# A change to a kernel

A Trainium2 kernel in raw Bass. Each change is traced through the code before it is run; then its result is given, and at the end why.

## The inputs

From the reference program:

~~~python
kernel_name = 'mk_xattn_ffn_d1_seqx_r4_17b2b6'
~~~

The reference program's inputs, by name, type and shape:

~~~text
x: float32 [1, 2048, 256]
ctx_1024: float32 [1, 1601, 256]
L0_xattn_w1: float32 [256, 1024]
L0_xattn_b1: float32 [1024]
L0_xattn_w2: float32 [1024, 256]
L0_xattn_b2: float32 [256]
L0_xattn_g1: float32 [256]
L0_xattn_beta1: float32 [256]
L0_xattn_g2: float32 [256]
L0_xattn_beta2: float32 [256]
L0_xattn_g3: float32 [256]
L0_xattn_beta3: float32 [256]
L0_ffn_wg: float32 [8, 256]
L0_ffn_w1: float32 [8, 512, 256]
L0_ffn_w3: float32 [8, 512, 256]
L0_ffn_w2: float32 [8, 256, 512]
~~~

## The kernel

This version passes the check below. Parts that the changes do not touch are left out, as marked.

~~~python
import numpy as np
import concourse.bass as bass
from concourse import mybir
from contextlib import ExitStack
F32, F16, U32, I32 = mybir.dt.float32, mybir.dt.float16, mybir.dt.uint32, mybir.dt.int32
ALU = mybir.AluOpType
ACT = mybir.ActivationFunctionType
X = mybir.AxisListType.X
P = 128
S, D = 2048, 256
L = 1601
DFF = 1024
NE, NI = 8, 512
TOP = 2
NT = S // P
# ... lines 16 to 20 left out
CH = 4 * P
TB = 4
NB = NT // TB
def full_tiles(blocks):
    return -(-(blocks * TB * TOP * P - NE * (P - 1)) // P)
PHASES = ((NB - 2, 0, full_tiles(NB - 2)),
# ... lines 27 to 35 left out
NJ = (TOP * S + NE * (P - 1)) // P
# ... lines 37 to 39 left out
RING, AHEAD, BEHIND = 4, 6, 3
SPARE = 4
def xattn_ffn_moe(nc, x, z, zT, w1, w2, wgT, we, b1, rows, out):
    with ExitStack() as ctx:
        def sb(name, shape, dt=F32):
            return ctx.enter_context(nc.sbuf_tensor(name, shape, dt))
        def sem(name):
            return ctx.enter_context(nc.semaphore(name))
# ... lines 48 to 63 left out
        vec = sb("vec", [P, 5, D])
# ... lines 65 to 81 left out
        xin = sb("xin", [P, 2, TB, D])
# ... lines 83 to 117 left out
        nrm = sb("nrm", [P, 2, D])
# ... lines 119 to 143 left out
        vals = sb("vals", [P, 3, NT, TOP], F16)
# ... lines 145 to 151 left out
        def inside(buf, at, shape, dt=F32):
            n = int(np.prod(shape[1:]))
            v = buf[:].rearrange("p a b -> p (a b)")[:, at:at + n].bitcast(dt)
            names = " ".join("abc"[:len(shape) - 1])
            return v.rearrange(f"p ({names}) -> p {names}", **{k: d for k, d in zip("abc", shape[1:])})
        lg = inside(u, 0, [P, TB, NE])
        top = inside(u, 32, [P, TB, 8])
        topi = inside(u, 64, [P, TB, 8], U32)
# ... lines 160 to 169 stand in the diff
        rgate = inside(qst, 5 * NJ, [P, NJ])
        differ = inside(qst, 6 * NJ, [P, NJ])
        before = inside(qst, 7 * NJ, [P, NJ], U32)
        tkey = inside(qst, 8 * NJ, [P, NJ])
        N2 = PHASES[2][2] - PHASES[2][1]
        padi = inside(qst, 9 * NJ, [P, 24])
        padded = inside(qst, 9 * NJ + 24, [P, N2])
        gf = inside(qst, 9 * NJ + 48, [P, TB, TOP])
        slotf = inside(qst, 9 * NJ + 56, [P, TB, TOP])
        sloti = inside(qst, 9 * NJ + 64, [P, TB, TOP], U32)
        rowi = inside(qst, 9 * NJ + 72, [P, TB, TOP], U32)
        bsum = inside(qst, 9 * NJ + 80, [P, NE])
        keys = inside(qst, 9 * NJ + 89, [P, NT, TOP])
        flat16 = qst[:].rearrange("p a b -> p (a b)").bitcast(F16)
        run = flat16[:, 18 * NJ + 242:18 * NJ + 242 + NB * NE].rearrange("p (j e) -> p j e", e=NE)
        places = flat16[:, 18 * NJ + 274:18 * NJ + 274 + NT * TOP].rearrange("p (t c) -> p t c", c=TOP)
# ... lines 186 to 197 left out
        ps = [ctx.enter_context(nc.psum_tensor(f"ps{n}", [P, CH], F32)) for n in range(8)]
        C_CH = -(-L // CH)
# ... lines 200 to 216 left out
        sm = {n: sem(n) for n in names}
# ... lines 218 to 252 left out
        def wait(eng, name, n):
            eng.wait_ge(sm[name], n)
# ... lines 255 to 268 left out
        def split_lo(dve, piece, g, q):
            dve.wait_ge(sm["st_hi"], g + 1)
            nc.vector.scalar_tensor_tensor(piece[3], piece[1](q), piece[4], piece[2], ALU.mult,
                                           ALU.subtract).then_inc(sm["st_lo"], 1)
# ... lines 273 to 320 left out
        def rest_lo(dve, m):
            piece = expert_piece(rest[m])
            wait(dve, "st_hi", G_FF + m + 1)
            nc.vector.scalar_tensor_tensor(piece[3], rest_place(m)[0], piece[4], piece[2], ALU.mult,
                                           ALU.subtract).then_inc(sm["st_lo"], 1)
# ... lines 326 to 330 left out
        AFTER = {5: 0, 9: 1, 13: 2, NT - 1: 3}
        AFTER_OF = {u: i for i, u in AFTER.items()}
        FIRST = {5: 0, 9: 1, 13: 2}
# ... lines 334 to 359 left out
        SELF_PIECES.update({s: 2 - s % 2 for s in range(25, 33)})
        SELF_PIECES.update({s: 1 for s in range(33, NG)})
        assert sum(SELF_PIECES.values()) == N_SELF
# ... lines 363 to 371 stand in the diff
            if t < 2:
                return psQ[t][:, P:P + D]
            return psT[0][:, :D] if t == 2 else psO[t % 2][:, D:]
        def psU(f):
            return ps[(f + 1) % 3]
        def spare(n):
            return 2 - 2 * (n % 2)
        def h_bank(j, half):
            return ps[3] if j < NB - 1 else ps[spare(H_AT) + half]
# ... lines 381 to 389 stand in the diff
        def last_bank(a):
            return ps[2 - 2 * ((NJ - 1) % 2) + a][:].bitcast(F16)[:, :CH]
        def x_bank(s):
            return psT[s % 2][:, D:].bitcast(F16)
        block = ctx.enter_context(nc.Block())
        def store_x1(sp, j):
            wait(sp, "n_x1", j + 1)
# ... lines 397 to 403 left out
        def _(sp):
            def load_x(b, name):
                sp.dma_start(xin[:, b % 2], x[b * TB * P:(b + 1) * TB * P, :].rearrange("(m p) d -> p m d", p=P)
# ... lines 407 to 416 left out
            sp.dma_start(vec[:].rearrange("p a d -> p (a d)"), rows[:5 * D].partition_broadcast(P)).then_inc(sm["vec_in"], 16)
# ... lines 418 to 425 left out
            def turn(t, p):
                a, b = TURNS[p]
                q = t % 2
                sp.wait_ge(sm["c_lo"], C_CH * t + (p + 1 if p < 2 else C_CH))
# ... lines 430 to 464 left out
            def act_turn(n):
# ... lines 466 to 468 left out
                wait(sp, "e_alo", n + 1)
# ... lines 470 to 474 left out
                rest_load(sp, m)
            store_x1(sp, 2)
            store_h(sp, 2)
# ... lines 478 to 484 stand in the diff
            wait(sp, "e_add0", 16 * ((NJ + 1) // 2))
            wait(sp, "e_add1", 16 * (NJ // 2))
        @block.gpsimd
        def _(pool):
# ... lines 489 to 511 left out
            def l0_vlo(b):
                wait(pool, "l0_vhi", b + 1)
                g.tensor_tensor(yvl[:, b * TB:(b + 1) * TB, :], y[:, b * TB:(b + 1) * TB, :],
                                yvh[:, b * TB:(b + 1) * TB, :D], ALU.subtract).then_inc(sm["l0_vlo"], 1)
# ... lines 516 to 537 left out
            def bc(row, n=TB):
                return vec[:, row, :].unsqueeze(1).broadcast_to([P, n, D])
# ... lines 540 to 542 left out
            def ln_affine(pre, i, q, row):
                pool.wait_ge(sm[pre + "rstd"], i + 1)
                g.tensor_scalar(nrm[:, q, :], u[:, q, :], mv[:, q, 0:1], rstd[:, q, :], ALU.subtract,
                                ALU.mult).then_inc(sm[pre + "nrm"], 1)
                pool.wait_ge(sm[pre + "nrm"], i + 1)
                g.tensor_tensor(nrm[:, q, :], nrm[:, q, :], vec[:, row, :], ALU.mult).then_inc(sm[pre + "gam"], 1)
                pool.wait_ge(sm[pre + "gam"], i + 1)
                g.tensor_tensor(y[:, i, :], nrm[:, q, :], vec[:, row + 1, :], ALU.add).then_inc(sm[pre + "y"], 1)
# ... lines 551 to 553 left out
            def s_affine(j):
                b = y[:, j * TB:(j + 1) * TB, :]
                wait(pool, "s_nrm", TB * (j + 1))
                g.tensor_tensor(b, b, bc(0), ALU.mult).then_inc(sm["s_gam"], 1)
                wait(pool, "s_gam", j + 1)
                g.tensor_tensor(b, b, bc(1), ALU.add).then_inc(sm["s_y"], 1)
# ... lines 560 to 570 left out
            wait(pool, "fill_out", 16 * 2 * SPARE)
            s_rstd(NB - 1)
            s_affine(NB - 1)
            def blk(j):
# ... lines 575 to 598 stand in the diff
                if j:
                    wait(pool, "r_logit", j)
                for m in range(TB):
                    g.tensor_scalar(h4[:, m, :], blk(j)[:, m, :], mv4[:, m, 0:1], rstd4[:, m:m + 1],
                                    ALU.subtract, ALU.mult).then_inc(sm["m_h"], 1)
            for i in range(NT):
                if i == 1:
                    wait(pool, "vec_in", 32)
                if i - 3 in FIRST and i != NT - 1:
                    h_norm(FIRST[i - 3])
# ... lines 609 to 622 stand in the diff
                return PHASES[p][0] * TB * P if p < 2 else S + SPARE * P
            def gather(n):
                if n >= RING:
                    wait(pool, "e_xtr", n - RING + 1)
                p = phase_of(n)
                wait(pool, "h_out", 16 * PHASES[p][0])
                wait(pool, "x1_out", 16 * min(NB - 1, PHASES[p][0]))
                wait(pool, "r_list", p + 1)
                g.indirect_dma_start(xg[:, n % RING, :], None, hrow[:rows_of(p), :],
                                     bass.IndirectOffsetOnAxis(ridx[:, n:n + 1], 0)).then_inc(sm[f"e_x{n % RING}"], 16)
            def add(n):
                p = phase_of(n)
                wait(pool, "x1_out", 16 * PHASES[p][0])
                if n in (1, 2) or n == PHASES[p][1] > 0:
                    wait(pool, f"e_add{1 - n % 2}", 16 * ((n - 1) // 2 + 1))
                elif n:
# ... lines 639 to 642 left out
                    g.tensor_tensor(gap[:, n:n + 1], expo[:, 0:1], expo[:, 0:1], ALU.mult)
                if 2 <= n < NJ - 1:
                    wait(pool, f"e_add{n % 2}", 16 * (n // 2))
# ... lines 646 to 661 stand in the diff
        def _(act_):
            a = nc.scalar
            def copy(o, i):
                return a.activation(o, i, ACT.Copy)
            def l0_his(b):
                for k in range(KD):
                    wait(act_, "l0_tr", KD * b + k + 1)
                    copy(yT[:, 0, k, b * TB:(b + 1) * TB, :],
                         ps[2 + k][:].rearrange("p (m t) -> p m t", m=TB)).then_inc(sm["l0_hi"], 1)
                copy(yvh[:, b * TB:(b + 1) * TB, :D], y[:, b * TB:(b + 1) * TB, :]).then_inc(sm["l0_vhi"], 1)
            def c_exps(t, c):
                q, w = t % 2, CW[c]
                act_.wait_ge(sm["c_bias"], t + 1)
                a.activation(row_cols(q, 0, c), ps[c][:, :w], ACT.Exp, bias=nbias[:, q, :], scale=SM)
                a.activation(ps[c][:, :w], ps[c][:, :w], ACT.Exp, bias=nbias[:, q, :], scale=SM,
# ... lines 677 to 680 left out
            def s_exps(s):
                w = width_of(GROUPS[s][1])
                wait(act_, "s_scores", s + 1)
                a.activation(p16[:, s % 4, 0, :w], ps[s % 2][:, :w], ACT.Exp, bias=shift[:], scale=SM).then_inc(sm["s_exp"], 1)
                a.activation(ps[s % 2][:, :w], ps[s % 2][:, :w], ACT.Exp, bias=shift[:], scale=SM).then_inc(sm["s_exp"], 1)
# ... lines 686 to 729 left out
            def h_copy(j, n):
                wait(act_, "h_tr", 2 * j + n + 1)
                copy(hT[:, 2 * n:2 * n + 2].rearrange("p m a k c -> p (m a k c)"),
                     h_bank(j, n)[:].bitcast(F16)).then_inc(sm["h_cp"], 1)
            def gates(j):
                wait(act_, "r_dl", j + 1)
                a.activation(ex[:], dl[:], ACT.Exp).then_inc(sm["r_exp"], 1)
            def rest_his(m):
                if m == 0:
                    act_.wait_ge(sm["c_scores"], C_CH * NT)
# ... lines 740 to 742 left out
            def ffn(u):
                j = UNITS[u][0]
                for f in range(KF):
                    relu(u, f)
                    if u in (1, 2) and f in (2, 3):
# ... lines 748 to 758 stand in the diff
            wait(act_, "b1_in", 16)
            for i in range(NT):
                if i not in AFTER:
# ... lines 762 to 766 left out
                else:
                    c_exps(i + 1, 0)
                    y_hi(u)
                    for c in range(1, C_CH):
# ... lines 771 to 774 left out
                        h_hi(u - 1)
                ffn(u)
                if not last:
# ... lines 778 to 784 stand in the diff
            def silu(n, q):
                act_.wait_ge(sm["e_up"], n + 1)
                a.activation(sil[:, q, :], ps[2 * q][:], ACT.Silu, scale=1.0 / WS).then_inc(sm["e_sil"], 1)
            def act_hi(n, s):
# ... lines 789 to 791 left out
                copy(arow[:, s, 0, :], ps[2 * (s % 2) + 1][:]).then_inc(sm["e_ahi"], 1)
# ... lines 793 to 795 left out
                    x_copy(n + 1, 1 - s % 2)
                act_hi(n, s)
            x_copy(0, 0)
# ... lines 799 to 804 stand in the diff
                    h_copy(NB - 1, 0)
                    h_copy(NB - 1, 1)
                x_copy(n + 1, 1 - n % 2)
                act_hi(n, n % RING)
                if n == H_AT - 1:
                    h_hi(NB - 1)
                if n == LOGITS_AT:
                    gates(NB - 1)
            for n in range(E_LOOP, NJ):
# ... lines 814 to 818 left out
        def _(pe):
# ... lines 820 to 848 left out
            def c_scores(t_, cs, first=False):
# ... lines 850 to 852 left out
                for c in cs:
                    if not first and t_ - 2 in FIRST:
# ... lines 855 to 857 left out
                        elif u:
                            wait(pe, "r_rk", u)
                            if u > 1:
                                wait(pe, "r_used", u - 1)
                    if first:
                        wait(pe, "s_lo", NG - 1 + c if c < 2 else 1)
                    else:
                        pe.wait_ge(sm["c_lo"], C_CH * (t_ - 1) + c + 1)
# ... lines 866 to 919 left out
            def c_pv(i):
# ... lines 921 to 927 left out
                if i - 1 in FIRST:
                    wait(pe, "n_u", TB * (FIRST[i - 1] + 1))
# ... lines 930 to 956 left out
            def up(u, f):
# ... lines 958 to 960 left out
                if u < 4 and f < 3:
                    pe.wait_ge(sm["c_lo"], C_CH * min(AFTER_OF[u] + 1, NT - 1) + (f + 1) % 3 + 1)
# ... lines 963 to 986 left out
            def h_trans(j, half):
                wait(pe, "m_hlo", j + 1)
                if j < NB - 1:
                    pe.wait_ge(sm["c_lo"], C_CH * min(AFTER_OF[j + 1] + 2, NT))
                if half and j < NB - 1:
                    wait(pe, "h_cp", 2 * j + 1)
                for m in range(2):
                    for a in range(2):
                        for k in range(KD):
                            c = (m * 2 * KD + a * KD + k) * P
                            r = t.transpose(h_bank(j, half)[:].bitcast(F16)[:, c:c + P],
                                            hs[:, 2 * half + m, a, k * P:(k + 1) * P], ident16[:])
                r.then_inc(sm["h_tr"], 1)
            def logits(j):
                wait(pe, "h_cp", 2 * (j + 1))
                for m in range(TB):
                    for k in range(KD):
                        r = mm3(lg_cols(j)[:, m * NE:(m + 1) * NE], lambda a: hT[:, m, a, k, :],
                                lambda b: wgs[:, b, k, :], k == 0, k == KD - 1)
                r.then_inc(sm["r_logit"], 1)
            def ranks(j):
                wait(pe, "consts", 23)
                wait(pe, "r_cho", j + 1)
                if j:
                    wait(pe, "r_run", j)
                for m in range(TB):
                    n = j * TB + m
                    o = rk_cols(j)[:, m * NE:(m + 1) * NE]
                    r = t.matmul(o, tri[:], cho[:, n, :], start=True, stop=n == 0)
                    for b in range(m):
                        r = t.matmul(o, ones[:], cho[:, j * TB + b, :], start=False, stop=j == 0 and b == m - 1)
                    if j:
                        r = t.matmul(o, ones[:], run[:, j - 1, :], start=False, stop=True)
                r.then_inc(sm["r_rank"], 1)
            def counts(p):
                wait(pe, "r_run", PHASES[p][0])
                t.matmul(count_cols(p), ones[:], run[:, PHASES[p][0] - 1, :], start=True,
                         stop=True).then_inc(sm["r_count"], 1)
            def make_lists(p):
                wait(pe, "r_made", p + 1)
                n = TB * TOP
                for k in range(pairs_of(p)):
                    r = t.matmul(list_cols(p), hot_rows(k // n)[:, k % n, :],
                                 spread(p)[:, k].rearrange("p a n -> p (a n)"),
                                 start=k == 0, stop=k == pairs_of(p) - 1)
                r.then_inc(sm["r_listed"], 1)
# ... lines 1033 to 1088 left out
            def e_ups(n, q):
                at = expert[n]
                pe.wait_ge(sm["e_xcp"], n + 1)
                if not (isinstance(n, int) and n < 2):
                    pe.wait_ge(sm["e_alo"], n - 1)
# ... lines 1094 to 1120 left out
            c_pv(NT - 1)
            up(3, 5)
            down(3, 2, i)
# ... lines 1124 to 1131 stand in the diff
            y_trans(4, i)
            down(3, 7, i)
# ... lines 1134 to 1170 stand in the diff
                if banks:
                    banks()
                e_ups(n, q)
                if between:
                    wait(pe, "e_alo", n)
# ... lines 1176 to 1180 left out
            def h_pair(j):
                h_trans(j, 0)
                h_trans(j, 1)
            def routed(j):
                ranks(j)
                counts(j - (NB - 3))
            def routing_read(j):
# ... lines 1188 to 1194 stand in the diff
                read[at] = lambda p=p: wait(pe, "r_list", p + 1)
            for n in range(2, E_LOOP):
                e_step(n, n % RING, True, work.get(n), read.get(n - 1))
            for n in range(E_LOOP, NJ):
                e_step(n, n % RING, n + 1 < NJ)
            def last_turn():
                for a, done in enumerate(("e_ahi", "e_alo")):
# ... lines 1202 to 1211 left out
        def _(dve):
            v = nc.vector
            links = [0]
            def link(ins):
                links[0] += 1
                ins.then_inc(sm["chain"], 1)
                dve.wait_ge(sm["chain"], links[0])
            def normalise(pre, src, q, i):
                dve.wait_ge(sm[pre + "rstd"], i + 1)
                v.tensor_scalar(nrm[:, q, :], src, mv[:, q, 0:1], rstd[:, q, :], ALU.subtract,
                                ALU.mult).then_inc(sm[pre + "nrm"], 1)
            def aggregate4(pre, b):
# ... lines 1224 to 1226 left out
                v.tensor_scalar(veps4[:], mv4[:, :, 1], EPS, None, ALU.add).then_inc(sm[pre + "var"], 1)
            def normalise4(pre, src, dst, b, done):
                wait(dve, pre + "rstd", b + 2 if pre == "l0_" else b + 1)
                for m in range(TB):
                    v.tensor_scalar(dst(m), src(m), mv4[:, m, 0:1], rstd4[:, m:m + 1], ALU.subtract,
                                    ALU.mult).then_inc(sm[done], 1)
# ... lines 1233 to 1242 left out
            def l0_los(b):
                for k in range(KD):
                    wait(dve, "l0_hi", KD * b + k + 1)
                    v.tensor_tensor(yT[:, 1, k, b * TB:(b + 1) * TB, :],
                                    ps[2 + k][:].rearrange("p (m t) -> p m t", m=TB),
                                    yT[:, 0, k, b * TB:(b + 1) * TB, :], ALU.subtract).then_inc(sm["l0_lo"], 1)
            def pair_stats(h):
# ... lines 1250 to 1256 left out
                v.tensor_scalar(veps4[:, 2 * h:2 * h + 2], mv4[:, 2 * h:2 * h + 2, 1], EPS, None,
                                ALU.add).then_inc(sm["l0_var"], 1)
            def pair_norm(h):
                wait(dve, "l0_rstd", h + 1)
                for m in (2 * h, 2 * h + 1):
                    v.tensor_scalar(y[:, m, :], y[:, m, :], mv4[:, m, 0:1], rstd4[:, m:m + 1], ALU.subtract,
                                    ALU.mult).then_inc(sm["l0_nrm"], 1)
# ... lines 1264 to 1269 left out
            def maxes(pre, q, c, w, scores):
                dve.wait_ge(sm[pre + "scores"], scores)
                v.tensor_reduce(cmax[:, q, c:c + 1], ps[c][:, :w], X, ALU.max).then_inc(sm[pre + "cmax"], 1)
            def bias(pre, q, n, i, count):
                dve.wait_ge(sm[pre + "cmax"], count)
                v.tensor_reduce(nmax[:, q, :], cmax[:, q, :n], X, ALU.max, negate=True).then_inc(sm[pre + "nmax"], 1)
                dve.wait_ge(sm[pre + "nmax"], i + 1)
                v.tensor_scalar(nbias[:, q, :], nmax[:, q, :], SM, None, ALU.mult).then_inc(sm[pre + "bias"], 1)
            def sums(pre, q, n, i, count):
                dve.wait_ge(sm[pre + "exp"], count)
                v.tensor_reduce(rsum[:, q, :], esum[:, q, :n], X, ALU.add).then_inc(sm[pre + "rsum"], 1)
                dve.wait_ge(sm[pre + "rsum"], i + 1)
                v.reciprocal(rinv[:, q, :], rsum[:, q, :]).then_inc(sm[pre + "rinv"], 1)
            def residual(pre, i, q):
                dve.wait_ge(sm[pre + "rinv"], i + 1)
                if i > 1:
                    dve.wait_ge(sm[pre + "nrm"], i - 1)
                dve.wait_ge(sm[pre + "pv"], i + 1)
                v.scalar_tensor_tensor(u[:, q, :], psO[q][:, :D], rinv[:, q, :], y[:, i, :], ALU.mult,
                                       ALU.add).then_inc(sm[pre + "u"], 1)
# ... lines 1290 to 1297 left out
            def row_var(pre, i, q):
                dve.wait_ge(sm[pre + "agg"], i + 1)
                v.tensor_scalar(veps[:, q, :], mv[:, q, 1:2], EPS, None, ALU.add).then_inc(sm[pre + "var"], 1)
# ... lines 1301 to 1306 left out
            def q_lo(t):
                dve.wait_ge(sm["c_qhi"], t + 1)
                v.tensor_tensor(qT[:, t % 2, 1, :, :], q_cols(t).rearrange("p (k t) -> p k t", k=KD),
                                qT[:, t % 2, 0, :, :], ALU.subtract).then_inc(sm["c_qlo"], 1)
# ... lines 1311 to 1316 left out
            def s_los(s):
                w = width_of(GROUPS[s][1])
                wait(dve, "s_exp", 2 * (s + 1))
                v.tensor_tensor(p16[:, s % 4, 1, :w], ps[s % 2][:, :w], p16[:, s % 4, 0, :w],
                                ALU.subtract).then_inc(sm["s_lo"], 1)
            def s_rows(j):
# ... lines 1323 to 1325 left out
                def add_to_y(m):
                    n = TB * j + m
                    wait(dve, "s_rinv", n + 1)
                    v.scalar_tensor_tensor(y[:, n, :], acc[m][:, :D], srinv[:, m:m + 1], y[:, n, :], ALU.mult,
                                           ALU.add).then_inc(sm["s_u"], 1)
# ... lines 1331 to 1338 left out
            def s_stats(j):
# ... lines 1340 to 1346 left out
                v.tensor_scalar(sveps[:], smv[:, :, 1], EPS, None, ALU.add).then_inc(sm["s_var"], 1)
            def s_norm(j):
                wait(dve, "s_rstd", j + 1)
                for m in range(TB):
                    v.tensor_scalar(y[:, TB * j + m, :], y[:, TB * j + m, :], smv[:, m, 0:1], srstd[:, m:m + 1],
                                    ALU.subtract, ALU.mult).then_inc(sm["s_nrm"], 1)
# ... lines 1353 to 1379 left out
            def c_los(t, c):
                q, w = t % 2, CW[c]
                dve.wait_ge(sm["c_exp"], C_CH * t + c + 1)
                v.tensor_tensor(row_cols(q, 1, c), ps[c][:, :w], row_cols(q, 0, c),
                                ALU.subtract).then_inc(sm["c_lo"], 1)
# ... lines 1385 to 1426 left out
            def y_lo(un):
                for k in range(KD):
                    wait(dve, "f_yhi", KD * un + k + 1)
                    v.tensor_tensor(ybT(un, 1, k)[:, cols(un)], psY(un, k), ybT(un, 0, k)[:, cols(un)],
                                    ALU.subtract).then_inc(sm["f_ylo"], 1)
            def hid_lo(un, f):
                n, w = un * KF + f, UNITS[un][2] * P
                wait(dve, "f_hi", n + 1)
                v.tensor_tensor(hidT[:, 1, n % 4, :w], psU(f)[:, :w], hidT[:, 0, n % 4, :w],
                                ALU.subtract).then_inc(sm["f_lo"], 1)
            def out_tile(j, m):
                n = j * TB + m
                wait(dve, "f_down", n + 1)
                wait(dve, "n_yb", j + 1)
                v.scalar_tensor_tensor(y[:, n, :], ps[4 + m][:, :D], 1.0 / WS, y[:, n, :],
                                       ALU.mult, ALU.add).then_inc(sm["n_u"], 1)
# ... lines 1443 to 1451 left out
            def blk(j, m):
                return y[:, j * TB + m, :]
# ... lines 1454 to 1458 left out
            def first_out(j):
                wait(dve, "n_rstd", j + 1)
                wait(dve, "n_cen", 1)
                wait(dve, "f_xb", j + 1)
# ... lines 1463 to 1465 left out
                r.then_inc(sm["n_x1"], 1)
            def x1_stats(j, m):
                wait(dve, "n_x1", j + 1)
                v.bn_stats(stat4[:, m, :], y[:, j * TB + m, :]).then_inc(sm["m_stat"], 1)
            def x1_aggr(j):
                wait(dve, "m_stat", TB * (j + 1))
                aggregate4("m_", j)
            def h_norm(j):
                if j:
                    wait(dve, "r_logit", j)
                normalise4("m_", lambda m: y[:, j * TB + m, :], lambda m: h4[:, m, :], j, "m_h")
            def h_lo(j):
                wait(dve, "m_hhi", j + 1)
                v.tensor_tensor(hs[:, :, 1, :], h4, hs[:, :, 0, :], ALU.subtract).then_inc(sm["m_hlo"], 1)
            def choose_read(j):
                wait(dve, "r_logit", j + 1)
                dve.wait_ge(sm["c_nrm"], AFTER_OF[min(j, 2) + 1] + 1)
                v.tensor_scalar(lg.rearrange("p m e -> p (m e)"), lg_cols(j), 1.0 / WS, None,
                                ALU.mult).then_inc(sm["r_lg"], 1)
            def choose(j):
                wait(dve, "r_lg", j + 1)
# ... lines 1487 to 1492 left out
                v.tensor_tensor(dl[:], top[:, :, 1], top[:, :, 0], ALU.subtract).then_inc(sm["r_dl"], 1)
# ... lines 1494 to 1498 left out
                v.tensor_tensor(cho[:, j * TB:(j + 1) * TB, :], oh[:, 0], oh[:, 1], ALU.add).then_inc(sm["r_cho"], 1)
                wait(dve, "r_cho", j + 1)
                link(v.tensor_reduce(bsum, cho[:, j * TB:(j + 1) * TB, :].rearrange("p m e -> p e m"), X, ALU.add))
                if j:
                    v.tensor_tensor(run[:, j, :], run[:, j - 1, :], bsum, ALU.add).then_inc(sm["r_run"], 1)
                else:
                    v.tensor_copy(run[:, j, :], bsum).then_inc(sm["r_run"], 1)
            def weigh(j):
                b = slice(j * TB, (j + 1) * TB)
                wait(dve, "r_exp", j + 1)
                link(v.tensor_scalar(den[:], ex[:], 1.0, 1.0 / GS, ALU.add, ALU.mult))
                link(v.reciprocal(gf[:, :, 0], den[:]))
                link(v.tensor_tensor(gf[:, :, 1], ex[:], gf[:, :, 0], ALU.mult))
                link(v.tensor_copy(vals[:, 1, b, :], gf))
                link(v.tensor_tensor(vals[:, 2, b, :], gf, vals[:, 1, b, :], ALU.subtract))
            def place_read(j):
                wait(dve, "r_rank", j + 1)
                if 0 < j < NB - 1:
                    wait(dve, "r_count", j)
                v.tensor_tensor(slot, rk_cols(j).rearrange("p (m e) -> p m e", m=TB),
# ... lines 1519 to 1532 stand in the diff
                dve.wait_ge(sm["c_pv"], NT - 1 if j < 2 else NT)
                link(v.tensor_tensor(hot_rows(j), iotaP[:].unsqueeze(1).broadcast_to([P, k, P]),
                                     places[:, b, :].rearrange("p t c -> p (t c)").unsqueeze(2).broadcast_to([P, k, P]),
                                     ALU.is_equal))
            def tiles_hot(p):
                _, n0, n1 = PHASES[p]
                k, n = pairs_of(p), n1 - n0
                dve.wait_ge(sm["c_pv"], NT)
                wait(dve, "r_tab", p + 1)
                link(v.tensor_tensor(hot_tiles(p), keys.rearrange("p t c -> p (t c)")[:, :k].unsqueeze(2).broadcast_to([P, k, n]),
                                     tkey[:, n0:n1].unsqueeze(1).broadcast_to([P, k, n]), ALU.is_equal))
            def spread_vals(p):
                _, n0, n1 = PHASES[p]
                k, n = pairs_of(p), n1 - n0
                for a in range(3):
                    r = v.tensor_tensor(spread(p)[:, :, a, :], hot_tiles(p),
                                        vals[:, a].rearrange("p t c -> p (t c)")[:, :k].unsqueeze(2).broadcast_to([P, k, n]),
                                        ALU.mult)
                r.then_inc(sm["r_made"], 1)
            def list_read(p):
                _, n0, n1 = PHASES[p]
                wait(dve, "r_listed", p + 1)
                o = list_cols(p).rearrange("p (a n) -> p a n", a=3)
                v.tensor_copy(rgate[:, n0:n1], o[:, 1, :])
                if p < 2:
                    link(v.tensor_scalar(ridx[:, n0:n1], o[:, 0, :], -1.0, None, ALU.add))
                else:
                    link(v.scalar_tensor_tensor(padded, o[:, 0, :], 0.0, padi[:, :n1 - n0], ALU.is_equal, ALU.mult))
                    link(v.scalar_tensor_tensor(ridx[:, n0:n1], o[:, 0, :], -1.0, padded, ALU.add, ALU.add))
                v.tensor_tensor(rgate[:, n0:n1], o[:, 2, :], rgate[:, n0:n1], ALU.add).then_inc(sm["r_list"], 1)
            def table_counts(p):
                wait(dve, "r_count", p + 1)
                if p < 2:
                    dve.wait_ge(sm["c_y"], 14 + 2 * p)
                cut = cuts if p == 2 else cutf
                v.tensor_tensor(used, count_cols(p).unsqueeze(2).broadcast_to([P, NE, NT]),
                                cut[:].unsqueeze(1).broadcast_to([P, NE, NT]), ALU.is_gt).then_inc(sm["r_used"], 1)
            def table_starts(p):
                _, n0, n1 = PHASES[p]
                nj, n = n1 - n0, NE - 1
                pa = past[:, :nj, :]
                wait(dve, "r_used", p + 1)
                link(v.tensor_reduce(ntile[:], used, X, ALU.add))
                if p:
                    link(v.tensor_tensor(rem[:], ntile[:], taken[:], ALU.subtract))
                else:
                    link(v.tensor_copy(rem[:], ntile[:]))
                link(v.tensor_tensor(upto, rem[:].unsqueeze(1).broadcast_to([P, NE, NE]), tri8[:], ALU.mult))
                link(v.tensor_reduce(icum[:], upto, X, ALU.add))
                link(v.tensor_tensor(pa, icum[:, :n].unsqueeze(1).broadcast_to([P, nj, n]),
                                     jot[:, :nj].unsqueeze(2).broadcast_to([P, nj, n]), ALU.is_le))
            def table(p):
                _, n0, n1 = PHASES[p]
                nj, n = n1 - n0, NE - 1
                pa, ju, at = past[:, :nj, :], jump[:, :nj, :], slice(n0, n1)
                link(v.tensor_scalar(skip[:], rem[:], -1.0, float(BL), ALU.mult, ALU.add))
                if p:
                    link(v.tensor_tensor(more[:, :n], taken[:, 1:], taken[:, :n], ALU.subtract))
                    link(v.tensor_tensor(skip[:, :n], skip[:, :n], more[:, :n], ALU.add))
                link(v.tensor_tensor(ju, pa, skip[:, :n].unsqueeze(1).broadcast_to([P, nj, n]), ALU.mult))
                v.tensor_reduce(tabf[:, 1, at], ju, X, ALU.add)
                link(v.tensor_reduce(tabf[:, 0, at], pa, X, ALU.add))
                v.tensor_scalar(tab[:, 0, at], tabf[:, 0, at], float(NP), None, ALU.mult)
                link(v.tensor_tensor(differ[:, n0 + 1:n1], tabf[:, 0, n0 + 1:n1], tabf[:, 0, n0:n1 - 1], ALU.not_equal))
                link(v.scalar_tensor_tensor(before[:, n0 + 1:n1], differ[:, n0 + 1:n1], 16.0, adds[:, n0:n1 - 1],
                                            ALU.mult, ALU.add))
                if p:
                    link(v.scalar_tensor_tensor(tkey[:, at], tabf[:, 1, at], taken[:, 0:1], jot[:, :nj], ALU.add, ALU.add))
                else:
                    link(v.tensor_tensor(tkey[:, at], tabf[:, 1, at], jot[:, :nj], ALU.add))
                v.tensor_scalar(tkey[:, at], tkey[:, at], float(P), None, ALU.mult).then_inc(sm["r_tab"], 1)
                if p < 2:
                    wait(dve, "r_tab", p + 1)
                    link(v.tensor_tensor(more[:], rem[:], icum[:], ALU.subtract))
                    link(v.tensor_scalar(more[:], more[:], float(nj), 0.0, ALU.add, ALU.max))
                    if p:
                        link(v.tensor_tensor(more[:], more[:], rem[:], ALU.min))
                        link(v.tensor_tensor(taken[:], taken[:], more[:], ALU.add))
                    else:
                        link(v.tensor_tensor(taken[:], more[:], rem[:], ALU.min))
            def routed(j):
                weigh(j)
                place(j)
            def moments(j):
                for m in range(TB):
                    out_stats(j, m)
                out_moments(j)
            for i in range(NT - 1):
# ... lines 1621 to 1624 left out
                un = AFTER[i]
# ... lines 1626 to 1638 left out
                hid_lo(un, 1)
                row_aggr("c_", i, q)
                row_var("c_", i, q)
                hid_lo(un, 2)
                for f in range(3, KF):
                    hid_lo(un, f)
                    split_chunk(split_lo, dve, un, f)
                    if un and f == 4:
                        choose_read(un - 1)
                        choose(un - 1)
                    if un and f == 6:
                        place_read(un - 1)
                        if un == 2:
                            table_counts(0)
                            table_starts(0)
# ... lines 1654 to 1661 stand in the diff
                c_max(i + 2, q, 2)
                c_max(i + 2, q, 3)
                c_bias(i + 2, q)
            i, q = NT - 1, (NT - 1) % 2
            rest_lo(dve, 0)
            for f in range(5):
# ... lines 1668 to 1703 stand in the diff
                                       ALU.mult).then_inc(sm["e_act"], 1)
            def act_lo(n, s):
                dve.wait_ge(sm["e_ahi"], n + 1)
                v.tensor_tensor(arow[:, s, 1, :], ps[2 * (s % 2) + 1][:], arow[:, s, 0, :],
                                ALU.subtract).then_inc(sm["e_alo"], 1)
            def weighted(n, s):
# ... lines 1710 to 1714 left out
                v.tensor_scalar(ys[:, s, :], psO[s % 2][:, :D], rgate[:, n:n + 1], 1.0 / (GS * WS),
                                ALU.mult, ALU.mult).then_inc(sm["e_y"], 1)
            def e_step(n, s):
                gated(n, s % 2)
# ... lines 1719 to 1731 stand in the diff
                    choose_read(j)
                if n == RANKS_AT:
                    place_read(j)
                    table_counts(2)
                if n in LISTS_AT:
                    list_read(LISTS_AT[n])
# ... lines 1738 to 1740 left out
                if n == LOGITS_AT:
                    choose(j)
                if n == RANKS_AT:
                    weigh(j)
# ... lines 1745 to 1769 stand in the diff
                e_step(n, n % RING)
            weighted(NJ - 3, (NJ - 3) % RING)
            wait(dve, "e_ltr", 2)
# ... lines 1773 to 1776 left out
def kernel(**inputs):
# ... lines 1778 to 1783 left out
    w13 = w13.reshape(NE, 2, KD, P, NI).transpose(0, 2, 1, 3, 4).reshape(NE, 2 * KD, P, CH)
# ... lines 1785 to 1804 left out
~~~

## The check

Each version is built for the chip and then run in the instruction-level simulator with its race detector on. The run must end, and the outputs must be finite and agree with the reference within bounds. A version can fail by a data race, a semaphore race, a deadlock, NaN or inf, wrong values, a read of memory that it has not written, or a refusal by the build. The simulator fills memory that was never written with NaN and refuses most reads of bytes that still belong to an earlier tile. The race detector takes semaphore waits and drains, with what follows from them, as order. Queue order serves between TensorE's matmuls and transposes, except in the row-tile case below; on another engine it does not order a compute instruction's write after an earlier compute instruction's read, whatever the distance. It also counts as data races, when nothing orders them, two engines on one PSUM bank and 32-partition quadrant, reads included; two matmuls from different row tiles of one tiling mode into one bank and quadrant; and two Pool instructions in which different Q7 cores both read or both write the same 16 partitions, the cores being counted from each operand's start partition. A wait on an engine's compute instruction covers its earlier compute instructions. Most reads of SBUF or PSUM bytes last written under another tensor's name are refused, padding included.

## Change 1, to the kernel above

~~~diff
--- before.py
+++ after.py
@@ -160,10 +160,10 @@
         oh = inside(u, 96, [P, TOP, TB, NE])
         slot = inside(u, 160, [P, TB, NE])
         prod = inside(u, 192, [P, TB, NE])
-        jump = inside(u, 224, [P, NJ, NE - 1])
+        jump = inside(u, D, [P, PHASES[2][2] - PHASES[2][1], NE - 1])
         used = inside(nrm, 0, [P, NE, NT])
         upto = inside(nrm, 128, [P, NE, NE])
-        past = inside(nrm, 192, [P, NJ, NE - 1])
+        past = inside(nrm, D, [P, PHASES[2][2] - PHASES[2][1], NE - 1])
         tabf = inside(qst, 0, [P, 2, NJ])
         tab = inside(qst, 2 * NJ, [P, 2, NJ], U32)
         ridx = inside(qst, 4 * NJ, [P, NJ], U32)
@@ -363,9 +363,9 @@
         def pieces_at(s):
             n = sum(SELF_PIECES[b] for b in SELF_PIECES if b < s)
             return range(n, n + SELF_PIECES.get(s, 0))
-        H_AT, LOGITS_AT, RANKS_AT = 7, 8, 9
-        LISTS_AT = {3: 1, RANKS_AT + 3: 2}
-        E_LOOP = 14
+        H_AT, LOGITS_AT, RANKS_AT = 8, 9, 10
+        LISTS_AT = {4: 1, RANKS_AT + 3: 2}
+        E_LOOP = 15
         def psY(u, k):
             return (psO[k] if u == 4 else psT[k])[:, :UNITS[u][2] * P]
         def q_cols(t):
@@ -381,9 +381,11 @@
         def lg_cols(j):
             return ps[3][:, P:P + TB * NE] if j < NB - 1 else ps[spare(LOGITS_AT)][:, :TB * NE]
         def rk_cols(j):
-            return ps[3][:, P + TB * NE:P + 2 * TB * NE] if j < NB - 1 else ps[spare(RANKS_AT) + 1][:, :TB * NE]
+            if j < 2:
+                return ps[3][:, P + TB * NE:P + 2 * TB * NE]
+            return ps[spare(1 if j == 2 else RANKS_AT) + 1][:, :TB * NE]
         def count_cols(p):
-            return ps[3 if p < 2 else spare(RANKS_AT)][:, CH - NE:]
+            return ps[(3, spare(1), spare(RANKS_AT))[p]][:, CH - NE:]
         def list_cols(p):
             bank = ps[3] if p == 0 else ps[spare([n for n in LISTS_AT if LISTS_AT[n] == p][0])]
             return bank[:, :3 * (PHASES[p][2] - PHASES[p][1])]
@@ -478,7 +480,7 @@
             for n in range(NJ):
                 if n < NJ - 1:
                     act_turn(n)
-                if n == 2:
+                if n == 4:
                     store_x1(sp, NB - 1)
                 if n == H_AT:
                     store_h(sp, NB - 1)
@@ -575,24 +577,32 @@
                 return y[:, j * TB:(j + 1) * TB, :]
             def x_beta(j):
                 wait(pool, f"x2_in{j % 2}", 16 * (j // 2 + 1))
-                g.tensor_tensor(xin[:, j % 2], xin[:, j % 2], bc(1), ALU.add).then_inc(sm["f_xb"], 1)
+                for m in range(TB):
+                    r = g.tensor_tensor(xin[:, j % 2, m, :], xin[:, j % 2, m, :], vec[:, 1, :], ALU.add)
+                r.then_inc(sm["f_xb"], 1)
             def y_b2(j):
                 wait(pool, "f_ytr", j + 1 if j < 3 else len(UNITS))
-                g.tensor_tensor(blk(j), blk(j), bc(4), ALU.add).then_inc(sm["n_yb"], 1)
+                for m in range(TB):
+                    r = g.tensor_tensor(blk(j)[:, m, :], blk(j)[:, m, :], vec[:, 4, :], ALU.add)
+                r.then_inc(sm["n_yb"], 1)
             def rstd_of(pre, j):
                 wait(pool, pre + "var", j + 1)
                 g.tensor_tensor(rstd4[:], veps4[:], expo[:], ALU.pow).then_inc(sm[pre + "rstd"], 1)
-            def out_norm(j):
+            def out_scaled(j):
                 rstd_of("n_", j)
                 wait(pool, "n_rstd", j + 1)
                 for m in range(TB):
                     g.tensor_scalar(blk(j)[:, m, :], blk(j)[:, m, :], mv4[:, m, 0:1], rstd4[:, m:m + 1],
                                     ALU.subtract, ALU.mult).then_inc(sm["n_nrm"], 1)
-                wait(pool, "n_nrm", TB * (j + 1))
-                g.tensor_tensor(blk(j), blk(j), bc(0), ALU.mult).then_inc(sm["n_gam"], 1)
-                wait(pool, "n_gam", j + 1)
+            def out_ends(j):
+                for m in range(TB):
+                    wait(pool, "n_nrm", TB * j + m + 1)
+                    g.tensor_tensor(blk(j)[:, m, :], blk(j)[:, m, :], vec[:, 0, :], ALU.mult).then_inc(sm["n_gam"], 1)
                 wait(pool, "f_xb", j + 1)
-                g.tensor_tensor(blk(j), blk(j), xin[:, j % 2], ALU.add).then_inc(sm["n_x1"], 1)
+                for m in range(TB):
+                    wait(pool, "n_gam", TB * j + m + 1)
+                    r = g.tensor_tensor(blk(j)[:, m, :], blk(j)[:, m, :], xin[:, j % 2, m, :], ALU.add)
+                r.then_inc(sm["n_x1"], 1)
             def h_norm(j):
                 rstd_of("m_", j)
                 wait(pool, "m_rstd", j + 1)
@@ -609,14 +619,16 @@
                 ln_rstd("c_", i, i % 2)
                 ln_affine("c_", i, i % 2, 2)
                 if i - 1 in FIRST:
-                    out_norm(FIRST[i - 1])
+                    out_scaled(FIRST[i - 1])
+                    if i != NT - 2:
+                        out_ends(FIRST[i - 1])
                 if i in FIRST:
                     j = FIRST[i]
                     y_b2(j)
                     x_beta(j)
+            out_ends(2)
             y_b2(NB - 1)
-            h_norm(2)
-            x_beta(NB - 1)
+            rstd_of("m_", 2)
             def phase_of(n):
                 return [p for p, (_, n0, n1) in enumerate(PHASES) if n0 <= n < n1][0]
             def rows_of(p):
@@ -646,16 +658,19 @@
                 wait(pool, "e_y", n + 1)
                 g.indirect_dma_start(out[:rows_of(p), :], bass.IndirectOffsetOnAxis(ridx[:, n:n + 1], 0),
                                      ys[:, n % RING, :], None, compute_op=ALU.add).then_inc(sm[f"e_add{n % 2}"], 16)
-            for n in range(AHEAD - 1):
-                gather(n)
+            gather(0)
+            gather(1)
+            x_beta(NB - 1)
+            gather(2)
+            gather(3)
+            rstd_of("n_", NB - 1)
+            gather(4)
             for n in range(NJ):
                 if n + AHEAD - 1 < NJ:
                     gather(n + AHEAD - 1)
                 if n:
                     add(n - 1)
-                if n == 1:
-                    rstd_of("n_", NB - 1)
-                if n == 2:
+                if n == 3:
                     rstd_of("m_", NB - 1)
             add(NJ - 1)
         @block.scalar
@@ -748,11 +763,9 @@
                         h_copy(j - 1, f - 2)
                     if u in (1, 2) and f == 6:
                         gates(j - 1)
-                    if u == 4 and f in (4, 5):
-                        h_copy(2, f - 4)
                     if u < 3:
                         split_chunk(split_hi, act_, u, f)
-                    if u == 4 and f == 1:
+                    if u == 4 and f == 5:
                         h_hi(2)
                     if u > 2 and f in REST_AT[u]:
                         rest_his(REST_AT[u][f])
@@ -778,7 +791,8 @@
                     split_step(split_hi, act_, i + 1)
             y_hi(4)
             ffn(4)
-            gates(2)
+            h_copy(2, 0)
+            h_copy(2, 1)
             def x_copy(n, q):
                 act_.wait_ge(sm["e_xtr"], n + 1)
                 copy(xT[:, q, :, :].rearrange("p b c -> p (b c)"), x_bank(q)).then_inc(sm["e_xcp"], 1)
@@ -799,6 +813,7 @@
             x_copy(1, 1)
             silu(0, 0)
             act_hi(0, 0)
+            gates(2)
             for n in range(1, E_LOOP):
                 silu(n, n % 2)
                 if n == H_AT:
@@ -1124,8 +1139,6 @@
             up(3, 6)
             down(3, 3, i)
             up(3, 7)
-            pe.wait_ge(sm["c_lo"], C_CH * NT)
-            make_lists(0)
             down(3, 4, i)
             down(3, 5, i)
             down(3, 6, i)
@@ -1134,37 +1147,39 @@
             up(4, 0)
             up(4, 1)
             up(4, 2)
+            pe.wait_ge(sm["c_lo"], C_CH * NT)
+            make_lists(0)
             down(4, 0, i)
             up(4, 3)
             down(4, 1, i)
             up(4, 4)
-            wait(pe, "r_list", 1)
-            h_trans(2, 0)
             down(4, 2, i)
             up(4, 5)
-            h_trans(2, 1)
             down(4, 3, i)
             up(4, 6)
-            logits(2)
             down(4, 4, i)
             up(4, 7)
             wait(pe, "n_u", NT - 2)
             x_trans(0, 0)
             x_trans(1, 1)
             down(4, 5, i)
+            wait(pe, "r_list", 1)
+            h_trans(2, 0)
             down(4, 6, i)
-            ranks(2)
-            counts(1)
+            h_trans(2, 1)
             down(4, 7, i)
+            logits(2)
             wait(pe, "r_tab", 1)
             expert_of(0)
             wait(pe, "f_lo", KF * len(UNITS))
             wait(pe, "st_lo", G_FF + len(rest))
             e_ups(0, 0)
-            wait(pe, "r_rk", NB - 1)
-            wait(pe, "r_used", 2)
+            wait(pe, "r_lg", NB - 1)
             e_ups(1, 1)
             x_trans(2, 2)
+            wait(pe, "e_alo", 1)
+            ranks(2)
+            counts(1)
             wait(pe, "n_u", NT)
             def e_step(n, s, nxt=True, between=None, banks=None):
                 q = s % 2
@@ -1188,7 +1203,7 @@
                 wait(pe, "r_rk", j + 1)
                 wait(pe, "r_used", j - (NB - 3) + 1)
             work = {H_AT: lambda: h_pair(NB - 1), LOGITS_AT: lambda: logits(NB - 1), RANKS_AT: lambda: routed(NB - 1)}
-            read = {H_AT: lambda: wait(pe, "h_cp", 2 * NB), LOGITS_AT: lambda: wait(pe, "r_lg", NB),
+            read = {1: lambda: routing_read(2), H_AT: lambda: wait(pe, "h_cp", 2 * NB), LOGITS_AT: lambda: wait(pe, "r_lg", NB),
                     RANKS_AT: lambda: routing_read(NB - 1)}
             for at, p in LISTS_AT.items():
                 work[at] = lambda p=p: make_lists(p)
@@ -1519,14 +1534,13 @@
                                 ebase[:].unsqueeze(1).broadcast_to([P, TB, NE]), ALU.add).then_inc(sm["r_rk"], 1)
             def place(j):
                 wait(dve, "r_rk", j + 1)
-                for c in range(TOP):
-                    link(v.tensor_tensor(prod, slot, oh[:, c], ALU.mult))
-                    link(v.tensor_reduce(slotf[:, :, c], prod, X, ALU.add))
                 b = slice(j * TB, (j + 1) * TB)
+                link(v.tensor_tensor(oh, oh, slot.unsqueeze(1).broadcast_to([P, TOP, TB, NE]), ALU.mult))
+                link(v.tensor_reduce(slotf.rearrange("p m c -> p c m"), oh, X, ALU.add))
                 link(v.tensor_copy(sloti, slotf))
                 link(v.tensor_scalar(rowi, sloti, P - 1, None, ALU.bitwise_and))
-                link(v.tensor_copy(places[:, b, :], rowi))
-                link(v.tensor_tensor(keys[:, b, :], slotf, places[:, b, :], ALU.subtract))
+                v.tensor_copy(places[:, b, :], rowi)
+                link(v.tensor_tensor(keys[:, b, :], sloti, rowi, ALU.subtract))
             def rows_hot(j):
                 b = slice(j * TB, (j + 1) * TB)
                 k = TB * TOP
@@ -1654,8 +1668,6 @@
                 if un:
                     routed(un - 1)
                 c_max(i + 2, q, 0)
-                if un == 2:
-                    table(0)
                 c_max(i + 2, q, 1)
                 for m in range(TB):
                     out_tile(un, m)
@@ -1668,36 +1680,40 @@
                 hid_lo(3, f)
                 if f in REST_AT[3]:
                     rest_lo(dve, REST_AT[3][f])
-            rows_hot(0)
-            rows_hot(1)
+            table(0)
             for f in ROWS:
                 f("c_", i, q)
-            tiles_hot(0)
-            spread_vals(0)
+            rows_hot(0)
             for f in range(5, KF):
                 hid_lo(3, f)
                 if f in REST_AT[3] and f < KF - 1:
                     rest_lo(dve, REST_AT[3][f])
-            for m in range(TB):
-                x1_stats(2, m)
-            x1_aggr(2)
             y_lo(4)
             rest_lo(dve, REST_AT[3][KF - 1])
-            list_read(0)
-            for m in range(2):
-                out_tile(NB - 1, m)
+            rows_hot(1)
+            tiles_hot(0)
+            spread_vals(0)
             for f in range(KF):
                 hid_lo(4, f)
+                if f == 0:
+                    list_read(0)
                 if f == 2:
+                    for m in range(TB):
+                        x1_stats(2, m)
+                    x1_aggr(2)
+                if f == 3:
+                    for m in range(2):
+                        out_tile(NB - 1, m)
+                if f == 4:
+                    h_norm(2)
+                if f == 5:
                     h_lo(2)
                 if f in REST_AT[4]:
                     rest_lo(dve, REST_AT[4][f])
+            for m in range(2, TB):
+                out_tile(NB - 1, m)
             choose_read(2)
             choose(2)
-            place_read(2)
-            table_counts(1)
-            for m in range(2, TB):
-                out_tile(NB - 1, m)
             def gated(n, q):
                 dve.wait_ge(sm["e_sil"], n + 1)
                 v.scalar_tensor_tensor(ps[2 * q + 1][:], ps[2 * q + 1][:], 1.0 / WS, sil[:, q, :], ALU.mult,
@@ -1719,13 +1735,14 @@
                 weighted(n - BEHIND, (n - BEHIND) % RING)
                 act_lo(n, s)
             j = NB - 1
-            routed(2)
             gated(0, 0)
             act_lo(0, 0)
-            table_starts(1)
+            moments(j)
             gated(1, 1)
+            place_read(2)
+            table_counts(1)
             act_lo(1, 1)
-            table(1)
+            routed(2)
             for n in range(2, E_LOOP):
                 gated(n, n % 2)
                 if n == LOGITS_AT:
@@ -1745,25 +1762,27 @@
                     place(j)
                     rows_hot(j)
                 if n == 2:
+                    table_starts(1)
+                    table(1)
+                if n == 3:
                     rows_hot(2)
                     tiles_hot(1)
                     spread_vals(1)
-                if n == 3:
-                    moments(j)
+                if n == 4:
                     centre(j)
-                if n == 4:
                     first_out(j)
+                if n == 5:
                     for m in range(TB):
                         x1_stats(j, m)
                     x1_aggr(j)
-                if n == 5:
+                if n == 6:
                     h_norm(j)
                 if n == H_AT - 1:
                     h_lo(j)
                 if n == RANKS_AT + 1:
                     table_starts(2)
+                    table(2)
                 if n == RANKS_AT + 2:
-                    table(2)
                     tiles_hot(2)
                     spread_vals(2)
             for n in range(E_LOOP, NJ):
~~~

### Trace

1. The hunks, in the diff's order:
- `jump`, `past` move to column D of `u`, `nrm` and shrink to the phase-2 width.
- Routing steps of the last block move one later: `H_AT, LOGITS_AT, RANKS_AT` = 8, 9, 10, `LISTS_AT` = {4, 13}, `E_LOOP` = 15.
- `rk_cols(2)`, `count_cols(1)` leave ps[3] for ps[1], ps[0].
- SP stores the last x1 at n = 4.
- Pool splits `x_beta`, `y_b2` and the final norm per tile; `n_gam` counts tiles; `h_norm(2)` goes to Vector.
- Pool: `x_beta(3)` and both last rstds move between gathers.
- ScalarE: `h_hi(2)`, `h_copy(2, *)`, `gates(2)` move.
- PE: lists, transposes, logits, ranks and counts move; a `read` entry at 1.
- Vector: `place` reworked, `table(0)` and much of block 2 and 3 reordered.

2. Sizes. `full_tiles(2)` = ceil((2048-1016)/128) = 9, `full_tiles(3)` = 17, NJ = 39. The printed pieces give phases 0..9, 9..17 and 17..39, so widths 9, 8, 22. 22*7 = 154 columns fit the 256 of a half, and `past[:, :nj]` never asks for more than 22.

3. Does `past` in `nrm[:, 1]` hit Pool's layer norm? `table_starts(0)` runs at i = 13, whose q is 1. `table_counts(0)` first waits `c_y` 14, so `ln_affine` of tiles 0 to 13 is complete. Tile 14 uses `nrm[:, 0]` only; tile 15 reuses `nrm[:, 1]`, but needs `c_rstd` 16, which follows Vector's ROWS of tile 15, and `table(0)` now stands before those. `used` and `upto` in half 0 are consumed through linked operations before tile 14's statistics. The delayed read of `past` is exactly what the new half protects.

4. Does `jump` in `u[:, 1]` collide with tile 15's residual? Pool's reads of tile 13's `u` are covered by `c_y` 14. The reduction of `ju` is unlinked, but the following `link(v.tensor_reduce(tabf[:, 0, at], pa, ...` is waited on and covers it. The residual write comes afterwards, so it is ordered.

5. `place`: `oh` [P,2,4,8] is multiplied in place by `slot` broadcast over TOP; three free dims, same order. The reduce gives [P,2,4] into `slotf` viewed c, m: the former values. `cho` has read `oh` earlier, with `r_cho` waited. `places` is unlinked, but the linked `keys` after it covers it. `sloti - rowi` are small non-negative integers, exact in fp32. Values are unchanged.

6. `h_norm(2)` on Vector waits `r_logit` 2 and `m_rstd` 3. Pool has made rstd for m_ 0, 1, and now `rstd_of("m_", 2)`. Are increments of `m_h` mixed? Pool's 8 precede its third `m_rstd`, and Vector adds 4 after it, reaching 12 in order. `h4`'s placement is in left-out lines; nothing printed shows a conflict.

7. Shared `stat4`, `mv4`, `rstd4`. `x1_stats(2)` waits `n_x1` 3, after Pool's `out_ends(2)`, hence after `out_scaled(2)` read `mv4`. `moments(3)` rewrites `mv4` after `h_lo(2)` waited `m_hhi` 3, which follows `m_h`. `rstd_of("n_", 3)` waits `n_var` 4, issued after Vector's `h_norm(2)` reads. These are closed.

8. Per-tile Pool ends: `n_nrm` reaches 4j+m+1 before each gamma; `n_gam` likewise before each add; `f_xb` j+1 sits on the last of four. With a wait covering earlier instructions, all four halves of `xin` are done. No printed wait keeps the old `n_gam` scale.

9. Bank ps[3], block 2. `make_lists(0)` writes after `c_lo` 64; `list_read(0)` follows `hid_lo(4, 0)`; PE waits `r_list` 1 before `h_trans(2, 0)`. The second half waits `h_cp` 5, logits wait `h_cp` 6, and `e_ups(1, 1)` into ps[2], ps[3] waits `r_lg` 3. Closed.

10. Banks ps[0], ps[1]. `spare(1)` = 0. `e_ups(0, 0)` fills both; silu, gated, act_hi and act_lo read them; PE waits `e_alo` 1 before `ranks(2)` and `counts(1)`. Vector reads them in `place_read(2)` and `table_counts(1)`; `e_step(2)` has `read.get(1)` = `routing_read(2)`, waiting `r_rk` 3 and `r_used` 2 before `e_ups(2, 0)`. Bank sharing between engines, which the Trainium skill's PSUM page calls a collision even for reads, is excluded.

11. Is there a cycle near the start? Vector: `y_lo(4)`, `spread_vals(0)`, `hid_lo(4, 0)`, `list_read(0)`. PE needs `f_ylo` for `up(4, 0..2)` and `hid_lo(3, 5..7)` for banks, all earlier on Vector. Then `make_lists(0)` gives `r_listed`. Pool reaches `rstd_of("m_", 2)` after `y_b2(3)`, which needs only `f_ytr` 5. `h_norm(2)` at f = 4, ScalarE's `h_hi(2)` after relu 5, `h_lo(2)` after `hid_lo(4, 5)`: forward only. `h_copy(2, *)` after `ffn(4)` matches PE's transposes after `down(4, 5)`.

12. Cycle in the expert phase? Pool's gathers 0 and 1 need `r_list` 1 and stored blocks 0 and 1; `rstd_of("n_", 3)` needs `moments(3)`, after `act_lo(0)`, which needs only gather 0. Gather 4 needs `e_xtr` 1. Pool's `rstd_of("m_", 3)` follows `add(2)`, so `e_y` 3, reached by Vector at step 5; `h_norm(3)` at step 6 can proceed. `x1_aggr` at step 5 comes before it. Gather 9 needs `r_list` 2, made at step 4. SP at n = 4 waits `n_x1` 4 from `first_out` at step 4, after `act_lo(4)`.

13. Last trips: h at 8 uses ps[2], ps[3], the pair not used by even steps; logits at 9 ps[0]; ranks at 10 ps[3] with counts ps[2]; lists at 13 ps[0]. Each bank is reread-protected by `read`, and 13 + 1 < 15. `table(2)` at 11 follows `table_counts(2)` at 10; hot tiles at 12, lists at 13. Gather 17 waits `r_list` 3 at Pool trip 12, after `add(10)` whose `e_y` 11 belongs to step 13; no loop arises.

14. Nothing found fails on the printed lines. The riskiest access is the reuse of ps[0] and ps[1] for block 2's ranks and counts, closed by `e_alo` 1 before it and `routing_read(2)` after it; next is `past` kept over tile 14, closed by the half it lies in. The left-out placement of `h4` leaves a remainder of doubt. The forecast is a pass.

Verdict before the run: it passes the check (chance of passing: 77 in 100).

### Result

The version passed the check. It also gave the right result on a Trainium2 chip.

## Why change 1 passed

A near version failed with a data race:

~~~text
PsumBankConflict: PSUM bank conflict (core 0): PE WRITE(ps0) and the earlier DVE READ(ps0) both use PSUM bank 0, partitions 0-31, and nothing orders them: the earlier instruction is DVE instruction #912 and engine PE is only synchronized with DVE instructions through #907.
Prior Instruction I-13467 : DVE TensorTensor wait:S[chain]>=115 out=[dt.float32@qst_set+212:[[512, 128], [1, 22]]] in=[dt.float32@ps0_set+44:[[512, 128], [1, 22]], dt.float32@qst_set+212:[[512, 128], [1, 22]]] op=AluOpType.add  update:S[r_list]++1
[cut]
~~~

From that version to this one:

~~~diff
--- before.py
+++ after.py
@@ -366,5 +366,5 @@
         H_AT, LOGITS_AT, RANKS_AT = 8, 9, 10
         LISTS_AT = {4: 1, RANKS_AT + 3: 2}
-        E_LOOP = 14
+        E_LOOP = 15
         def psY(u, k):
             return (psO[k] if u == 4 else psT[k])[:, :UNITS[u][2] * P]
~~~

The place most easily broken is the last list's bank. `RANKS_AT + 3` is now 13, so `make_lists(2)` runs on PE in `e_step(13)` and writes `ps[spare(13)]`, which is ps[0]. Vector's `list_read(2)` reads it there. Step 14 is even, so its `e_ups` fills ps[0] and ps[1] again.

The guard is `read[13]`, a `wait(pe, "r_list", p + 1)` for count 3. Only the loop `for n in range(2, E_LOOP)` passes it, as `read.get(n - 1)` at n = 14. `E_LOOP = 15` makes 14 the last trip, so `banks()` runs before `e_ups(14, 0)`.

With 14, step 14 falls to `e_step(n, n % RING, n + 1 < NJ)`, which passes no `banks`. Of the two printed waits left in `e_ups`, `e_xcp` is on ScalarE's copy, and the one on Vector is `e_alo` at n - 1 = 13, reached by `act_lo(12)`, ahead of `list_read(2)` on Vector. The message fits. The read is the final add of `list_read(2)`: `qst_set+212` is 5*39 + 17, `ps0_set+44` is 2*22, and it increments `r_list`. PE was synchronized through #907 only, not #912. The PE instruction is cut off; `e_ups(14, 0)` is likely.

The message states the rule: two engines on one PSUM bank and the same partitions need an order. The Trainium skill's PSUM page says such a collision is a hardware error, reads included.

The trace in hindsight. The deciding step is 13: "Each bank is reread-protected by `read`, and 13 + 1 < 15" is exactly the inequality the near version broke, though the step gives it one clause and does not name step 14's `e_ups`.

False words in step 8: "all four halves of xin". `xin` is `[P, 2, TB, D]`, so it has two halves; the four instructions cover the TB tiles of one half. False words in step 12: `act_lo(0)` "needs only gather 0". PE issues `x_trans(1, 1)` before `e_ups(0, 0)`, and ScalarE's `x_copy(1, 1)` stands before `silu(0, 0)`, so gather 1 is needed too; Pool issues it before `rstd_of("n_", NB - 1)` as well, so no cycle follows.

Left-out lines bear on step 6 (where `h4` lies), steps 3 and 4 (`ROWS`), step 11 (the waits of `up`, and `UNITS`) and step 12 (where `act_lo` and `weighted` stand in the loop). The pass settles the `h4` doubt for the simulator's run; the chip's right result is separate evidence.

To carry over. When scheduled work on a reused PSUM bank moves later, check that the loop which issues its guarding wait still reaches the next step. Here the last entry of `LISTS_AT` plus one must stay below `E_LOOP`.
